# A change to a kernel

A Trainium2 kernel in raw Bass. Each change is traced through the code before it is run; then its result is given, and at the end why.

## The inputs

From the reference program:

~~~python
kernel_name = 'mk_conv_preact_d2_conv_nchw256_r2_909901'
_drawn_inputs = setup_inputs
def setup_inputs(seed: int=0):
    np.random.seed(seed)
    _w = jnp.asarray
    def _rec_inputs():
        import jax
        import jax.numpy as jnp
        _gk = jax.random.key(seed)
        x = -0.000125 + 0.9999 * jax.random.normal(jax.random.fold_in(_gk, 1), (2, 128, 128, 128), jnp.float32)
        return x
    x = _rec_inputs()
    def _L0_conv_setup():
        import jax, jax.numpy as jnp
        import numpy as np
        DIM = 128
        NUM_HEADS = 16
        WS = 8
        key = jax.random.key(seed)
        ks = jax.random.split(key, 6)
        B, C, H, W = (2, DIM, 128, 128)
        std = 1.0 / np.sqrt(C)
        x = jax.random.normal(ks[0], (B, C, H, W), dtype=jnp.float32)
        ac_w = jax.random.normal(ks[1], (C,), dtype=jnp.float32) * std
        ac_b = jax.random.normal(ks[2], (C,), dtype=jnp.float32) * 0.01
        qkv_w = jax.random.normal(ks[3], (3 * C, C), dtype=jnp.float32) * std
        proj_w = jax.random.normal(ks[4], (C, C), dtype=jnp.float32) * std
        proj_b = jax.random.normal(ks[5], (C,), dtype=jnp.float32) * 0.01
        return {'x': x, 'ac_w': ac_w, 'ac_b': ac_b, 'qkv_w': qkv_w, 'proj_w': proj_w, 'proj_b': proj_b}
    _L0_conv_all = _L0_conv_setup()
    _L0_conv_in = {k: v for k, v in _L0_conv_all.items() if k in ('ac_w', 'ac_b', 'qkv_w', 'proj_w', 'proj_b')}
    del _L0_conv_all
    def _L1_conv_setup():
        import jax, jax.numpy as jnp
        import numpy as np
        key = jax.random.key(seed)
        k1, k2, k3 = jax.random.split(key, 3)
        B, C, H, Wd = (16, 128, 56, 56)
        inp = jax.random.normal(k1, (B, C, H, Wd), dtype=jnp.float32)
        W = jax.random.normal(k2, (C, C, 3, 3), dtype=jnp.float32) / np.sqrt(C * 9)
        bias = jax.random.uniform(k3, (C, 1, 1), dtype=jnp.float32)
        return {'inp': inp, 'W': W, 'bias': bias}
    _L1_conv_all = _L1_conv_setup()
    _L1_conv_in = {k: v for k, v in _L1_conv_all.items() if k in ('W', 'bias')}
    del _L1_conv_all
    return {'x': x, 'L0_conv_ac_w': _L0_conv_in['ac_w'], 'L0_conv_ac_b': _L0_conv_in['ac_b'], 'L0_conv_qkv_w': _L0_conv_in['qkv_w'], 'L0_conv_proj_w': _L0_conv_in['proj_w'], 'L0_conv_proj_b': _L0_conv_in['proj_b'], 'L1_conv_W': _L1_conv_in['W'], 'L1_conv_bias': _L1_conv_in['bias']}
def setup_inputs(seed=0):
    import zlib
    import numpy as np
    out = dict(_drawn_inputs(seed))
    spreads = {}
    factors = {'L0_conv_ac_b': 40.345, 'L0_conv_proj_b': 5.661}
    for name, (base, spread) in spreads.items():
        noise = np.random.default_rng([zlib.crc32(name.encode()), seed]).standard_normal(out[name].shape)
        drawn = base * np.exp(spread * noise) if base else spread * noise
        out[name] = jnp.asarray(drawn.astype(out[name].dtype))
    for name, factor in factors.items():
        out[name] = (out[name] * factor).astype(out[name].dtype)
    return out
~~~

## The kernel

This version passes the check below. Parts that the changes do not touch are left out, as marked.

~~~python
from contextlib import ExitStack
import concourse.bass as bass
from concourse import mybir
F32 = mybir.dt.float32
F16 = mybir.dt.float16
ALU = mybir.AluOpType
ACT = mybir.ActivationFunctionType
AX = mybir.AxisListType
P = 128
BATCH = 2
C = 128
SIDE = 128
PIX = SIDE * SIDE
HEADS, HD, WS = 16, 8, 8
WIN = WS * WS
GROUPS, GC = 32, 4
EPS = 1e-5
UW = 8
UT = UW * WIN
# ... lines 20 to 33 stand in the diff
CONV_SCALE = 256.0
TINY = 1e-12
# ... lines 36 to 41 left out
ROW_TAPS = 3
MATS = PLANES * ROW_TAPS
LOADS = 8
# ... lines 45 to 58 stand in the diff
        w_hi = sb("w_hi", [P, 3, P], F16)
        w_lo = sb("w_lo", [P, 3, P], F16)
        pw = sb("pw", [P, P])
        c_hi = sb("c_hi", [P, MATS, P], F16)
        c_lo = sb("c_lo", [P, MATS, P], F16)
        ident = sb("ident", [P, P])
        share = sb("share", [P, P])
        vecs = sb("vecs", [P, 4])
        st = sb("st", [P, UNITS, 6])
        sc = sb("sc", [P, 24])
# ... lines 69 to 75 stand in the diff
            return work[:, at:at + n]
        aff = part(0, 512)
        gpre = part(512, 512)
        g32 = part(1024, 512)
        qk = part(1536, 1024).bitcast(F16).rearrange("p (s t) -> p s t", s=4)
        probs = part(2560, 2 * 1024).rearrange("p (s t) -> p s t", s=2)
        rec = [part(4608 + 32 * h, 32).rearrange("p (a e) -> p a e", e=2) for h in range(2)]
        o_n = [part(4672 + 256 * h, 256) for h in range(2)]
        o_t = part(5184, 512)
# ... lines 85 to 92 left out
        raw_proj = part(384, 128)
        raw_conv = part(640, C * TAPS).rearrange("p (i k) -> p i k", k=TAPS)
        mixed = part(1792, 2 * ROW_TAPS * C).rearrange("p (m k i) -> p m k i", m=2, k=ROW_TAPS)
        outer = part(2560, ROW_TAPS * C).rearrange("p (k i) -> p k i", k=ROW_TAPS)
        middle = part(2944, ROW_TAPS * C).rearrange("p (k i) -> p k i", k=ROW_TAPS)
        ones = work[0:2, 3328:3328 + P]
        ps = ctx.enter_context(nc.psum_tensor("ps", [P, 8, 512], F32))
# ... lines 100 to 106 stand in the diff
            names[name] = (s, per)
            return s
        aff_done = sem("aff_done"); gpre_done = sem("gpre_done"); g32_done = sem("g32_done")
        g_hi_done = sem("g_hi_done"); g_lo_done = sem("g_lo_done")
        q_done = sem("q_done"); k_done = sem("k_done"); v_done = sem("v_done")
        q_hi_done = sem("q_hi_done"); q_lo_done = sem("q_lo_done")
# ... lines 113 to 125 stand in the diff
        x_hi_done = sem("x_hi_done", PLANES); x_lo_done = sem("x_lo_done", PLANES)
        conv_done = sem("conv_done", PLANES); m0_out = sem("m0_out"); m1_out = sem("m1_out"); m2_out = sem("m2_out", 2)
        m3_out = sem("m3_out"); cadd_done = sem("cadd_done")
        out_done = sem("out_done", 16); next_in = sem("next_in", 16); nbn_done = sem("nbn_done")
        settled = sem("settled")
        w_in = sem("w_in"); x_in = [sem(f"x_in{i}") for i in range(LOADS)]; kept_done = sem("kept_done")
        pool_set = sem("pool_set"); pe_step = sem("pe_step"); act_step = sem("act_step")
        dve_step = sem("dve_step"); coef_ready = sem("coef_ready"); pads_zero = sem("pads_zero")
        aggr_done = sem("aggr_done"); gmean_done = sem("gmean_done"); dev_done = sem("dev_done")
        gvar_done = sem("gvar_done"); var_done = sem("var_done"); root_done = sem("root_done")
        amax_done = sem("amax_done"); diag_done = sem("diag_done"); scaled_done = sem("scaled_done")
# ... lines 137 to 139 left out
        def after(eng, s, unit, k=None):
            name = next(n for n, (h, _) in names.items() if h is s)
            per = names[name][1]
            eng.wait_ge(s, unit * per + (AHEAD * per + (per if k is None else k)))
            if eng is nc.sync:
                settle(eng)
        def settle(eng):
            eng.sem_inc(settled, 1)
        def pixels(u):
            return (u // ACROSS) * WS, (u % ACROSS) * UCOL
        block = ctx.enter_context(nc.Block())
        def iterations(eng, b, one, late=None):
# ... lines 152 to 167 stand in the diff
            with eng.Fori(0, (CUNITS - 4) // 2) as t:
                one(t * 2 + 2, 0, False, False)
                one(t * 2 + 3, 1, False, False)
            for t in range(CUNITS - 2, CUNITS):
                one(t, t % 2, False, t == CUNITS - 1)
        def peeled(i, k):
            return isinstance(i, int) and i == k
        def before_last(t):
            return 1 if peeled(t, CUNITS - 2) else 0
        def column(buf, s):
            return buf[:, :, s:s + SIDE - 1:2]
        def outputs(buf, s):
# ... lines 180 to 192 stand in the diff
            sp.dma_start(vecs[:, 3:4], conv_b.rearrange("c a b -> c (a b)")).then_inc(w_in, 16)
# ... lines 194 to 235 stand in the diff
                    after(sp, cadd_done, n)
                    after(sp, out_done, n - 1)
                    sp.dma_start(out[b, :, bass.ds(t * CROWS, CROWS), :], c_out[par][:, :, :]).then_inc(out_done, 16)
                def conv_one(t, par, top, bottom):
                    n = t + b * CUNITS
                    def refill(s, event):
                        sp.dma_start(img[:, bass.ds(s * CROWS, CROWS), :],
                                     x[b + 1, :, bass.ds(s * CROWS, CROWS), :]).then_inc(event, 16)
                    if b + 1 < BATCH and peeled(t, CUNITS - 2):
                        after(sp, cx_done, n + 1)
                        sp.wait_ge(kept_done, 2)
# ... lines 247 to 256 left out
                conv_units(sp, b, conv_one)
            after(sp, out_done, BATCH * CUNITS - 1)
        @block.gpsimd
        def _(pool):
            g = nc.gpsimd
            g.memset(ident[:, :], 0.0).then_inc(pool_set, 1)
            pool.wait_ge(pool_set, 1)
            g.memset(share[:, :], 1.0 / GC).then_inc(pool_set, 1)
# ... lines 265 to 308 stand in the diff
                        after(pool, res_done, n - 2)
                        g.tensor_tensor(here, here, res.rearrange("p (r c) -> p r c", r=WS), ALU.add).then_inc(x1_done, 1)
                def last_unit():
                    residual(CUNITS - 1, b * CUNITS - 1, 1, kept[1])
                iterations(pool, b, one, late=last_unit if b else None)
# ... lines 314 to 348 left out
        def _(act):
# ... lines 350 to 357 left out
            a.copy(w_hi[:, :, :], ps[:, 0, 0:3 * P].rearrange("p (t d) -> p t d", t=3)).then_inc(act_step, 1)
            act.wait_ge(pe_step, 4)
            a.copy(pw[:, :], ps[:, 1, 0:P]).then_inc(act_step, 1)
# ... lines 361 to 370 stand in the diff
                def one(i, m, on):
                    n = i + b * UNITS
                    def exps(d, p):
                        after(act, st_done, d, p + 1)
# ... lines 375 to 388 stand in the diff
                        after(act, q_done, n + 2)
                        after(act, q_sent, n + 1)
                        a.copy(qk[:, 1, :], ps[:, GA, :]).then_inc(q_hi_done, 1)
                    if "R" in on:
                        after(act, proj_done, n - 2)
                        after(act, x1_done, n - 3)
# ... lines 395 to 414 stand in the diff
                        row, col = pixels(i + 4)
                        if peeled(i, -4):
                            act.wait_ge(coef_ready, 2 * b + 1)
                            after(act, x_lo_done, b * CUNITS - 1)
# ... lines 419 to 437 stand in the diff
                    after(act, conv_done, n, 2)
                    after(act, out_done, n - 2)
                    a.activation(outputs(c_out[par], 1), ps[:, PLANES * par + 1, :], ACT.Identity,
                                 scale=ws[:, R_CONV:R_CONV + 1], bias=vecs[:, 3:4]).then_inc(m1_out, 1)
                def conv_one(t, par, top, bottom):
                    n = t + b * CUNITS
                    def normed(t, n, r0, r1):
                        after(act, even_planes, n - 1)
                        after(act, odd_planes, n - 1)
                        a.activation(cx[:, r0:r1, 1:1 + SIDE], img[:, bass.ds(t * CROWS - 1 + r0, r1 - r0), :],
                                     ACT.Identity, scale=cf[:, C_SLOPE:C_SLOPE + 1], bias=cf[:, C_OFF:C_OFF + 1]).then_inc(cx_done, 1)
                    def high(i, n):
                        after(act, (even_planes, odd_planes)[i % 2], n, i // 2 + 1)
                        after(act, conv_done, n - 1, i + 1)
                        a.copy(x_hi[:, i, :, :], plane[i]).then_inc(x_hi_done, 1)
# ... lines 453 to 469 left out
        def _(dve):
            v = nc.vector
            chain = [0]
            def link(ins):
# ... lines 474 to 485 stand in the diff
            link(v.reciprocal(ws[:, 6:8], am[:, 6:8]))
            for col, src, f in ((S_QKV, ws[:, 6:7], QKV_SCALE), (S_CONV, ws[:, 7:8], CONV_SCALE),
                                (R_QKV, am[:, 6:7], 1.0 / QKV_SCALE), (R_CONV, am[:, 7:8], 1.0 / CONV_SCALE)):
                link(v.tensor_scalar(ws[:, col:col + 1], src, f, None, ALU.mult))
            link(v.tensor_scalar(ws[:, 5:6], ws[:, R_QKV:R_QKV + 1], HD ** -0.5, None, ALU.mult))
# ... lines 491 to 502 left out
            for i in range(UNITS):
                if i % 4 == 0 and i <= 12:
                    if i == 0:
                        hi, lo, src = w_hi[:, :, :], w_lo[:, :, :], ps[:, 0, 0:3 * P]
                        dve.wait_ge(act_step, 1)
                    else:
                        j = i // 4 - 1
                        hi, lo, src = c_hi[:, 4 * j:4 * j + 4, :], c_lo[:, 4 * j:4 * j + 4, :], ps[:, 2 + j, :]
                        dve.wait_ge(act_step, 3 + j)
                    link(v.tensor_tensor(lo, src.rearrange("p (t d) -> p t d", d=P), hi, ALU.subtract))
                dve.wait_ge(x_in[i * LOADS // UNITS], 16)
                stats = v.bn_stats(st[:, i, :], flat[:, i * UT:(i + 1) * UT])
            link(stats)
            def norm(k):
# ... lines 517 to 526 left out
                v.tensor_scalar(gv, ps[:, NORM, 1:2], EPS, None, ALU.add).then_inc(var_done, 1)
# ... lines 528 to 535 left out
            for b in range(BATCH):
# ... lines 537 to 544 left out
                def one(i, m, on):
                    n = i + b * UNITS
                    def divide(d, h):
                        bank = ps[:, PV_B + h, 0:2 * HP * VC].rearrange("p (a c) -> p a c", c=VC)
                        after(dve, pv_done, d, 2 * h + 2)
                        v.reciprocal(rec[h], bank[:, :, 2 * HD:VC]).then_inc(rec_done, 1)
                        after(dve, rec_done, d, h + 1)
                        after(dve, ot_done, d - 1, h + 1)
                        v.tensor_tensor(o_n[h].rearrange("p (a e d) -> p a e d", e=2, d=HD),
                                        bank[:, :, 0:2 * HD].rearrange("p a (e d) -> p a e d", e=2),
                                        rec[h].unsqueeze(3).broadcast_to([P, 2 * HP, 2, HD]), ALU.mult).then_inc(o_done, 1)
                    def row_max(p):
# ... lines 557 to 564 stand in the diff
                    if "D" in on:
                        after(dve, m_hi_done, n)
                        v.scalar_tensor_tensor(out=m_pair[:, 1, :], in0=ps[0:PAIRS * HEADS, M_B, 0:P], scalar=1.0 / PAIR_MAX,
                                               in1=m_pair[:, 0, :], op0=ALU.mult, op1=ALU.subtract).then_inc(m_lo_done, 1)
# ... lines 569 to 584 stand in the diff
                    if "R" in on:
                        row, col = pixels(i - 2)
# ... lines 587 to 589 left out
                    if "C" in on:
                        row_max(3)
                    if "G" in on:
# ... lines 593 to 595 left out
                        v.scalar_tensor_tensor(out=gpre.rearrange("p (r c) -> p r c", r=WS),
# ... lines 597 to 599 left out
                                               op0=ALU.subtract, op1=ALU.mult).then_inc(gpre_done, 1)
# ... lines 601 to 618 left out
                def outputs_of(n, par, steps=(0, 1, 2, 3)):
                    for step in steps:
                        m, to, old, col, event = sums_of[step]
                        after(dve, (m1_out, m0_out, m0_out, m2_out)[step], n)
                        after(dve, conv_done, n, m + 1)
                        v.scalar_tensor_tensor(out=outputs(c_out[par], to), in0=ps[:, PLANES * par + m, :],
                                               scalar=ws[:, col:col + 1], in1=outputs(c_out[par], old),
                                               op0=ALU.mult, op1=ALU.add).then_inc(event, 1)
                def conv_one(t, par, top, bottom):
                    n = t + b * CUNITS
                    def even_plane(k, t, n):
# ... lines 630 to 637 left out
                        v.tensor_tensor(plane[2 * k], column(cx, a), column(cx, c), ALU.subtract).then_inc(even_planes, 1)
                    def low(i, n):
                        after(dve, x_hi_done, n, i + 1)
                        v.tensor_tensor(x_lo[:, i, :, :], plane[i], x_hi[:, i, :, :], ALU.subtract).then_inc(x_lo_done, 1)
# ... lines 642 to 681 left out
                if b + 1 < BATCH:
                    after(dve, nbn_done, CUNITS - 1)
# ... lines 684 to 690 stand in the diff
            t_.matmul(ps[:, 0, 0:2], ones[:, :], am[0:2, 4:6], start=True, stop=True).then_inc(pe_step, 1)
            pe.wait_ge(scaled_done, 1)
            for k in range(3):
                mm = t_.transpose(ps[:, 0, k * P:(k + 1) * P], raw_qkv[:, k, :], ident[:, :])
            mm.then_inc(pe_step, 1)
            mm = t_.transpose(ps[:, 1, 0:P], raw_proj, ident[:, :])
            mm.then_inc(pe_step, 1)
            pe.wait_ge(scaled_done, 2)
            for q in range(MATS):
                i, k = divmod(q, ROW_TAPS)
                src = mixed[:, i - 1, k, :] if i in (1, 2) else raw_conv[:, :, 3 * k + (0 if i == 0 else 2)]
                mm = t_.transpose(ps[:, 2 + q // 4, (q % 4) * P:(q % 4 + 1) * P], src, ident[:, :])
                if q % 4 == 3:
                    mm.then_inc(pe_step, 1)
            def norm_mean(k):
                pe.wait_ge(aggr_done, k + 1)
                t_.matmul(ps[:, NORM, 0:1], share[:, :], sc[:, 0:1], start=True, stop=True).then_inc(gmean_done, 1)
            def norm_variance(k):
                pe.wait_ge(dev_done, k + 1)
                t_.matmul(ps[:, NORM, 1:2], share[:, :], sc[:, 3:4], start=True, stop=True).then_inc(gvar_done, 1)
            def three(o, lhs_hi, lhs_lo, rhs_hi, rhs_lo, first=True, last=True):
                t_.matmul(o, lhs_hi, rhs_hi, start=first, stop=False)
                t_.matmul(o, lhs_lo, rhs_hi, start=False, stop=False)
                return t_.matmul(o, lhs_hi, rhs_lo, start=False, stop=last)
            norm_mean(0)
            norm_variance(0)
            for b in range(BATCH):
# ... lines 718 to 757 stand in the diff
                        after(pe, exp_done, d, p + 1)
                        if p == 0:
                            after(pe, v_out, d)
                        if p % 2 == 0:
                            after(pe, o_done, d - 1, p // 2 + 1)
                        if p == 2 and "D" in on:
                            after(pe, m_lo_done, d + 1)
# ... lines 765 to 773 stand in the diff
                        after(pe, o_done, d, h + 1)
                        for a in range(2):
                            mm = t_.transpose(ps[:, GA, h * 256 + a * P:h * 256 + a * P + P], o_n[h][:, a * P:a * P + P],
                                              ident[:, :])
                        mm.then_inc(ot_done, 1)
# ... lines 779 to 839 stand in the diff
                norm_variance(2 * b + 1)
                def conv_one(t, par, top, bottom):
                    n = t + b * CUNITS
                    for i in range(PLANES):
# ... lines 844 to 846 left out
                        for k in range(ROW_TAPS):
                            q = i * ROW_TAPS + k
                            mm = three(ps[:, bank, :], c_hi[:, q, :], c_lo[:, q, :],
                                       x_hi[:, i, k:k + CROWS, :], x_lo[:, i, k:k + CROWS, :],
                                       first=(k == 0), last=(k == ROW_TAPS - 1))
                        mm.then_inc(conv_done, 1)
# ... lines 853 to 876 left out
~~~

## The check

Each version is built for the chip and then run in the instruction-level simulator with its race detector on. The run must end, and the outputs must be finite and agree with the reference within bounds. A version can fail by a data race, a semaphore race, a deadlock, NaN or inf, wrong values, a read of memory that it has not written, or a refusal by the build. The simulator fills memory that was never written with NaN and refuses most reads of bytes that still belong to an earlier tile.

## Change 1, to the kernel above

~~~diff
--- before.py
+++ after.py
@@ -20,14 +20,16 @@
 UCOL = UW * WS
 ACROSS = SIDE // UCOL
 UNITS = PIX // UT
-HG, HJ = 4, 4
+HR, HG, HJ = 2, 4, 2
 PAIRS = UW // 2
 PARTS = 3
 ROWS = HJ * HD * PARTS
-MROWS = 2 * HJ
+HROWS = HD * PARTS
 HP = HEADS // 2
 VC = 2 * HD + 2
 BUFS = 3
+TWO = 2
+TURN = 6
 G_MAX = 6.0
 PAIR_MAX = 4096.0
 QKV_SCALE = PAIR_MAX / (G_MAX * C)
@@ -45,14 +47,15 @@
 AHEAD = 4
 def build(nc, x, ac_w, ac_b, qkv_w, proj_w, proj_b, conv_w, conv_b, out):
     stackd = nc.dram_tensor("stack_scratch", [BUFS, 2, P, PARTS, UT], F16, kind="Internal").ap()
-    maxd = nc.dram_tensor("max_scratch", [BUFS, PAIRS * HEADS, 2, P], F16, kind="Internal").ap()
     ctx = ExitStack()
     with ctx:
         def sb(name, shape, dt=F32):
             return ctx.enter_context(nc.sbuf_tensor(name, shape, dt))
         img = sb("img", [P, SIDE, SIDE])
-        q_stack = sb("q_stack", [P, BUFS, HG, UT], F16)
-        k_stack = sb("k_stack", [P, BUFS, HG, HJ, UT], F16)
+        q_pl = sb("q_pl", [P, TWO, HG, UT], F16)
+        k_bd = sb("k_bd", [P, TWO, HG, HJ, UT], F16)
+        k_pl = sb("k_pl", [P, TWO, HG, UT], F16)
+        q_bd = sb("q_bd", [P, TWO, HG, HJ, UT], F16)
         v_ext = sb("v_ext", [P, BUFS, UW, HP, VC])
         g_hi = sb("g_hi", [P, BUFS, UT], F16)
         g_lo = sb("g_lo", [P, BUFS, UT], F16)
@@ -69,7 +72,7 @@
         cf = sb("cf", [P, 12])
         am = sb("am", [P, 8])
         ws = sb("ws", [P, 8])
-        m_all = sb("m_all", [P, 2, HG, PAIRS, HJ])
+        m_all = sb("m_all", [P, 2, HEADS, PAIRS])
         m_pair = sb("m_pair", [PAIRS * HEADS, 2, P], F16)
         work = sb("work", [P, 8468])
         def part(at, n):
@@ -100,7 +103,6 @@
         S_B, ST_B, PV_B, GA, GB = 0, 2, 4, 6, 7
         M_B = PV_B + 1
         NORM = 0
-        mask4 = sb("mask4", [P, HJ])
         names = {}
         def sem(name, per=1):
             s = ctx.enter_context(nc.semaphore(name))
@@ -113,13 +115,14 @@
         k_hi_done = sem("k_hi_done"); k_lo_done = sem("k_lo_done")
         v_out = sem("v_out", 2)
         q_sent = sem("q_sent", 32); k_sent = sem("k_sent", 32)
-        q_in = sem("q_in", 16); k_in = sem("k_in", 64)
+        qc_in = sem("qc_in", 32); kc_in = sem("kc_in", 64)
+        qd_in = sem("qd_in", 64); kd_in = sem("kd_in", 32)
         s_done = sem("s_done", 4); max_done = sem("max_done", 4)
         mt_done = sem("mt_done"); m_hi_done = sem("m_hi_done"); m_lo_done = sem("m_lo_done")
-        m_sent = sem("m_sent", 16); m_in = sem("m_in", 16)
+        m_in = sem("m_in", 64)
         st_done = sem("st_done", 4); exp_done = sem("exp_done", 4); pv_done = sem("pv_done", 4)
         rec_done = sem("rec_done", 2); o_done = sem("o_done", 2)
-        ot_done = sem("ot_done", 2); ot_out = sem("ot_out", 2)
+        ot_done = sem("ot_done", 2); ot_out = sem("ot_out")
         proj_done = sem("proj_done"); res_done = sem("res_done"); x1_done = sem("x1_done")
         bn_done = sem("bn_done")
         cx_done = sem("cx_done"); even_planes = sem("even_planes", 2); odd_planes = sem("odd_planes", 2)
@@ -152,16 +155,16 @@
             def active(i):
                 return {s for s, lead in (("G", 4), ("H", 3), ("B", 2), ("C", 1), ("D", 0), ("E", -1), ("R", -2))
                         if 0 <= i + lead < UNITS}
-            first, turns = 2, (UNITS - 6) // BUFS
+            first, turns = 2, (UNITS - 6) // TURN
             for i in range(-4, first):
                 if i == -2 and late:
                     late()
-                one(i, i % BUFS, active(i))
+                one(i, i % TURN, active(i))
             with eng.Fori(0, turns) as t:
-                for k in range(BUFS):
-                    one(t * BUFS + (first + k), (first + k) % BUFS, active(first))
-            for i in range(first + turns * BUFS, UNITS + 2):
-                one(i, i % BUFS, active(i))
+                for k in range(TURN):
+                    one(t * TURN + (first + k), (first + k) % TURN, active(first))
+            for i in range(first + turns * TURN, UNITS + 2):
+                one(i, i % TURN, active(i))
         def conv_units(eng, b, one):
             one(0, 0, True, False)
             one(1, 1, False, False)
@@ -180,13 +183,15 @@
             return buf.rearrange("p r (c e) -> p (r c) e", e=2)[:, :, s]
         def v_heads(e):
             rows = slice(64 * e, 64 * e + 64)
-            return ps[rows, GB, :].rearrange("p (a d) -> p a d", d=HD)
+            return ps[rows, GA, :].rearrange("p (a d) -> p a d", d=HD)
         A_SLOPE, A_OFF, A_MEAN, C_SLOPE, C_OFF = 0, 1, 2, 3, 4
         S_QKV, S_CONV, R_QKV, R_CONV, R_EXP, R_RES, R_MINUS = 0, 1, 2, 3, 4, 5, 6
         @block.sync
         def _(sp):
             sp.dma_start(raw_qkv, qkv_w.rearrange("(t d) c -> d t c", t=3)).then_inc(w_in, 16)
-            sp.dma_start(raw_proj, proj_w).then_inc(w_in, 16)
+            for c in range(2):
+                sp.dma_start(raw_proj.rearrange("o (a j c d) -> o a j c d", j=HJ, c=2, d=HD)[:, :, :, c, :],
+                             proj_w.rearrange("o (a c j d) -> o a c j d", c=2, j=HJ, d=HD)[:, :, c, :, :]).then_inc(w_in, 16)
             sp.dma_start(raw_conv, conv_w.rearrange("o i h w -> o i (h w)")).then_inc(w_in, 16)
             for i, v in enumerate((ac_w, ac_b, proj_b)):
                 sp.dma_start(vecs[:, i:i + 1], v.rearrange("(c a) -> c a", a=1)).then_inc(w_in, 16)
@@ -194,42 +199,50 @@
             rows = SIDE // LOADS
             for i in range(LOADS):
                 sp.dma_start(img[:, rows * i:rows * i + rows, :], x[0, :, rows * i:rows * i + rows, :]).then_inc(x_in[i], 16)
-            sp.wait_ge(pool_set, 12)
-            sp.wait_ge(act_step, 9)
+            sp.wait_ge(pool_set, 10)
             for b in range(BATCH):
                 def one(i, m, on):
                     n = i + b * UNITS
-                    n_r = HD * PARTS
-                    def write(d, mb, which):
-                        lo, hi, into, sent = ((q_lo_done, q_hi_done, q_in, q_sent),
-                                              (k_lo_done, k_hi_done, k_in, k_sent))[which]
-                        after(sp, into, d - 1)
+                    def write(d, which):
+                        lo, hi, sent = ((q_lo_done, q_hi_done, q_sent), (k_lo_done, k_hi_done, k_sent))[which]
                         after(sp, lo, d)
                         after(sp, hi, d)
-                        to = stackd[mb, which]
+                        to = stackd[(m + 2) % BUFS, which]
                         sp.dma_start(to[:, 0:2, :], qk[:, 2 * which:2 * which + 2, :]).then_inc(sent, 16)
                         sp.dma_start(to[:, 2, :], qk[:, 1 + which, :]).then_inc(sent, 16)
+                    def plain(to, src, event):
+                        rows = src.rearrange("(r g a) s t -> r (a s) g t", r=HR, g=HG)
+                        for r in range(HR):
+                            sp.dma_start(to[64 * r:64 * r + ROWS, :, :], rows[r]).then_inc(event, 16)
+                    def spread(to, src, event):
+                        rows = src.rearrange("(r g j d) s t -> r j (d s) g t", r=HR, g=HG, j=HJ)
+                        for r in range(HR):
+                            for j in range(HJ):
+                                at = 64 * r + HROWS * j
+                                sp.dma_start(to[at:at + HROWS, :, j, :], rows[r, j]).then_inc(event, 16)
                     if "D" in on:
-                        after(sp, m_in, n - 1)
                         after(sp, m_hi_done, n)
                         after(sp, m_lo_done, n)
-                        sp.dma_start(maxd[m], m_pair[:, :, :]).then_inc(m_sent, 16)
-                        after(sp, m_sent, n)
-                        after(sp, st_done, n - BUFS)
-                        sp.dma_start(q_stack[ROWS:ROWS + MROWS, m, :, :].rearrange("r g (p t) -> r (g p) t", p=PAIRS),
-                                     maxd[m].rearrange("(a j) s t -> (j s) a t", j=HJ)).then_inc(m_in, 16)
+                        after(sp, st_done, n - TWO)
+                        for r in range(HR):
+                            for k in range(2):
+                                at = 64 * r + ROWS + k
+                                sp.dma_start(q_bd[at:at + 1, m % TWO, :, :, :].rearrange("o g j (p t) -> o (g j p) t", p=PAIRS),
+                                             m_pair[32 * r:32 * r + 32, k, :]).then_inc(m_in, 16)
                     if "B" in on:
-                        d, mb = n + 2, (m + 2) % BUFS
-                        k_rows = stackd[mb, 1].rearrange("(g j d) s t -> j (d s) g t", g=HG, j=HJ)
-                        write(d, mb, 0)
-                        write(d, mb, 1)
-                        after(sp, q_sent, d)
-                        after(sp, st_done, d - BUFS)
-                        sp.dma_start(q_stack[0:ROWS, mb, :, :],
-                                     stackd[mb, 0].rearrange("(g r) s t -> (r s) g t", g=HG)).then_inc(q_in, 16)
-                        after(sp, k_sent, d)
-                        for j in range(HJ):
-                            sp.dma_start(k_stack[n_r * j:n_r * j + n_r, mb, :, j, :], k_rows[j]).then_inc(k_in, 16)
+                        after(sp, qd_in, n - 1)
+                        after(sp, kd_in, n - 1)
+                        write(n + 2, 1)
+                        write(n + 2, 0)
+                        after(sp, k_sent, n + 2)
+                        after(sp, s_done, n)
+                        spread(k_bd[:, m % TWO, :, :, :], stackd[(m + 2) % BUFS, 1], kc_in)
+                        after(sp, q_sent, n + 2)
+                        plain(q_pl[:, m % TWO, :, :], stackd[(m + 2) % BUFS, 0], qc_in)
+                    if "C" in on:
+                        after(sp, st_done, n + 1 - TWO)
+                        spread(q_bd[:, (m + 1) % TWO, :, :, :], stackd[(m + 1) % BUFS, 0], qd_in)
+                        plain(k_pl[:, (m + 1) % TWO, :, :], stackd[(m + 1) % BUFS, 1], kd_in)
                 iterations(sp, b, one)
                 def store(t, par):
                     n = t + b * CUNITS
@@ -265,44 +278,37 @@
             pool.wait_ge(pool_set, 2)
             g.memset(ones[:, :], 1.0).then_inc(pool_set, 1)
             pool.wait_ge(pool_set, 3)
-            g.memset(mask4[ROWS:P, :], -PAIR_MAX).then_inc(pool_set, 1)
+            g.memset(m_all[:, 1, :, :], 0.0).then_inc(pool_set, 1)
             pool.wait_ge(pool_set, 4)
-            g.memset(m_all[:, 1, :, :, :], 0.0).then_inc(pool_set, 1)
-            pool.wait_ge(pool_set, 5)
             g.affine_select(out=ident[:, :], in_=ident[:, :], compare_op=ALU.not_equal, fill=1.0,
                             base=0, pattern=[[-1, P]], channel_multiplier=1).then_inc(pool_set, 1)
-            pool.wait_ge(pool_set, 6)
+            pool.wait_ge(pool_set, 5)
             sv = share[:, :].rearrange("p (a c) -> p a c", c=GC)
             g.affine_select(out=sv, in_=sv, compare_op=ALU.is_ge, fill=0.0,
                             base=0, pattern=[[-GC, GROUPS], [0, GC]], channel_multiplier=1).then_inc(pool_set, 1)
-            pool.wait_ge(pool_set, 7)
-            mv = mask4[ROWS:P, :]
-            g.affine_select(out=mv, in_=mv, compare_op=ALU.is_ge, fill=0.0,
-                            base=0, pattern=[[-2, HJ]], channel_multiplier=1).then_inc(pool_set, 1)
-            pool.wait_ge(pool_set, 8)
+            pool.wait_ge(pool_set, 6)
             g.affine_select(out=sv, in_=sv, compare_op=ALU.is_ge, fill=0.0,
                             base=GC - 1, pattern=[[GC, GROUPS], [0, GC]], channel_multiplier=-1).then_inc(pool_set, 1)
+            pool.wait_ge(pool_set, 7)
+            g.memset(k_bd[:, :, :, :, :].bitcast(F32), 0.0).then_inc(pool_set, 1)
+            pool.wait_ge(pool_set, 8)
+            g.memset(q_bd[:, :, :, :, :].bitcast(F32), 0.0).then_inc(pool_set, 1)
             pool.wait_ge(pool_set, 9)
-            g.affine_select(out=mv, in_=mv, compare_op=ALU.is_ge, fill=0.0,
-                            base=1, pattern=[[2, HJ]], channel_multiplier=-1).then_inc(pool_set, 1)
+            g.memset(k_pl[:, :, :, :], -PAIR_MAX).then_inc(pool_set, 1)
             pool.wait_ge(pool_set, 10)
-            g.memset(k_stack[:, :, :, :, :].bitcast(F32), 0.0).then_inc(pool_set, 1)
+            g.memset(v_ext[:, :, :, :, :], 0.0).then_inc(pool_set, 1)
             pool.wait_ge(pool_set, 11)
-            g.memset(q_stack[ROWS:P, :, :, :], 0.0).then_inc(pool_set, 1)
-            pool.wait_ge(pool_set, 12)
-            g.memset(v_ext[:, :, :, :, :], 0.0).then_inc(pool_set, 1)
-            pool.wait_ge(pool_set, 13)
             ve = v_ext[:, :, :, :, :].rearrange("p m w h v -> p (m w h) v")
             g.memset(ve[0:64, :, 2 * HD:2 * HD + 1], 1.0).then_inc(pool_set, 1)
-            pool.wait_ge(pool_set, 14)
+            pool.wait_ge(pool_set, 12)
             g.memset(ve[64:P, :, 2 * HD + 1:VC], 1.0).then_inc(pool_set, 1)
-            pool.wait_ge(pool_set, 15)
+            pool.wait_ge(pool_set, 13)
             for b in range(BATCH):
                 def one(i, m, on):
                     n = i + b * UNITS
                     if "H" in on:
                         after(pool, g_hi_done, n + 3)
-                        g.tensor_tensor(g_lo[:, m, :], g32, g_hi[:, m, :], ALU.subtract).then_inc(g_lo_done, 1)
+                        g.tensor_tensor(g_lo[:, m % BUFS, :], g32, g_hi[:, m % BUFS, :], ALU.subtract).then_inc(g_lo_done, 1)
                     if "R" in on:
                         row, col = pixels(i - 2)
                         here = img[:, bass.ds(row, WS), bass.ds(col, UCOL)]
@@ -361,10 +367,6 @@
             for j in range(MATS // 4):
                 act.wait_ge(pe_step, 5 + j)
                 a.copy(c_hi[:, 4 * j:4 * j + 4, :], ps[:, 2 + j, :].rearrange("p (t d) -> p t d", d=P)).then_inc(act_step, 1)
-            act.wait_ge(pool_set, 11)
-            for j in range(HJ):
-                rows = k_stack[ROWS:ROWS + MROWS, :, :, j, :].rearrange("p m g t -> p (m g) t")
-                a.activation(rows, rows, ACT.Identity, bias=mask4[ROWS:ROWS + MROWS, j:j + 1]).then_inc(act_step, 1)
             for b in range(BATCH):
                 root(2 * b)
                 act.preload_act_table_set("natural_log_exp_and_others")
@@ -375,14 +377,18 @@
                         after(act, pv_done, d, p - 1)
                         a.activation(probs[:, p % 2, :], ps[:, ST_B:ST_B + 2, :].rearrange("p w t -> p (w t)"), ACT.Exp,
                                      scale=ws[:, R_EXP:R_EXP + 1]).then_inc(exp_done, 1)
-                    def turned(d, h):
-                        after(act, ot_done, d, h + 1)
+                    def turned(d):
+                        after(act, ot_done, d)
                         after(act, proj_done, d - 1)
-                        a.copy(o_t[:, 256 * h:256 * h + 256], ps[:, GA, 256 * h:256 * h + 256]).then_inc(ot_out, 1)
+                        a.copy(o_t, ps[:, GA, :]).then_inc(ot_out, 1)
                     if "D" in on:
                         after(act, mt_done, n)
-                        after(act, m_sent, n - 1)
+                        after(act, m_in, n - 1)
                         a.mul(m_pair[:, 0, :], ps[0:PAIRS * HEADS, M_B, 0:P], 1.0 / PAIR_MAX).then_inc(m_hi_done, 1)
+                    if "B" in on:
+                        after(act, k_done, n + 2)
+                        after(act, k_sent, n + 1)
+                        a.copy(qk[:, 2, :], ps[:, GB, :]).then_inc(k_hi_done, 1)
                     if "E" in on:
                         exps(n - 1, 2)
                     if "B" in on:
@@ -395,20 +401,23 @@
                         a.activation(res.rearrange("p (y n x) -> p n y x", y=WS, n=UW),
                                      ps[:, GB, :].rearrange("p (n y x) -> p n y x", y=WS, n=UW), ACT.Identity,
                                      scale=ws[:, R_QKV:R_QKV + 1], bias=vecs[:, 2:3]).then_inc(res_done, 1)
+                    if "E" in on:
+                        exps(n - 1, 3)
                     if "B" in on:
-                        after(act, k_done, n + 2)
-                        after(act, k_sent, n + 1)
-                        a.copy(qk[:, 2, :], ps[:, GB, :]).then_inc(k_hi_done, 1)
-                    if "E" in on:
-                        exps(n - 1, 3)
+                        mb = (m + 2) % BUFS
+                        if peeled(i, -2) and b == 0:
+                            act.wait_ge(pool_set, 13)
+                        after(act, v_done, n + 2)
+                        after(act, pv_done, n + 2 - BUFS)
+                        for e in range(2):
+                            a.copy(v_ext[64 * e:64 * e + 64, mb, :, :, HD * e:HD * e + HD].rearrange("p w h d -> p (w h) d"),
+                                   v_heads(e)).then_inc(v_out, 1)
                     if "H" in on:
                         after(act, g32_done, n + 3)
                         after(act, v_done, n)
                         if peeled(i, -2) and b:
                             after(act, cadd_done, b * CUNITS - 1)
-                        a.copy(g_hi[:, m, :], g32).then_inc(g_hi_done, 1)
-                    if "E" in on:
-                        turned(n - 1, 0)
+                        a.copy(g_hi[:, m % BUFS, :], g32).then_inc(g_hi_done, 1)
                     if "D" in on:
                         exps(n, 0)
                     if "G" in on:
@@ -419,19 +428,10 @@
                         after(act, gpre_done, n + 3)
                         a.activation(aff.rearrange("p (r c) -> p r c", r=WS), img[:, bass.ds(row, WS), bass.ds(col, UCOL)],
                                      ACT.Identity, scale=cf[:, A_SLOPE:A_SLOPE + 1], bias=cf[:, A_OFF:A_OFF + 1]).then_inc(aff_done, 1)
-                    if "B" in on:
-                        mb = (m + 2) % BUFS
-                        if peeled(i, -2) and b == 0:
-                            act.wait_ge(pool_set, 15)
-                        after(act, v_done, n + 2)
-                        after(act, pv_done, n + 2 - BUFS)
-                        for e in range(2):
-                            a.copy(v_ext[64 * e:64 * e + 64, mb, :, :, HD * e:HD * e + HD].rearrange("p w h d -> p (w h) d"),
-                                   v_heads(e)).then_inc(v_out, 1)
                     if "D" in on:
                         exps(n, 1)
                     if "E" in on:
-                        turned(n - 1, 1)
+                        turned(n - 1)
                 iterations(act, b, one, late=(lambda: first_out(b * CUNITS - 1, 1)) if b else None)
                 root(2 * b + 1)
                 def first_out(n, par):
@@ -474,12 +474,12 @@
                 chain[0] += 1
                 ins.then_inc(dve_step, 1)
                 dve.wait_ge(dve_step, chain[0])
-            dve.wait_ge(w_in, 16 * 7)
+            dve.wait_ge(w_in, 16 * 8)
             v.tensor_reduce(am[:, 0:1], raw_qkv, AX.XY, ALU.max, apply_absolute_value=True).then_inc(amax_done, 1)
             v.tensor_reduce(am[:, 1:2], raw_conv, AX.XY, ALU.max, apply_absolute_value=True).then_inc(amax_done, 1)
             dve.wait_ge(pe_step, 1)
             link(v.tensor_reduce(am[0:2, 2:3], ps[0:2, 0, 0:P], AX.X, ALU.max))
-            dve.wait_ge(pool_set, 6)
+            dve.wait_ge(pool_set, 5)
             v.tensor_scalar(am[0:2, 4:6], ident[0:2, 0:2], am[0:2, 2:3], None, ALU.mult).then_inc(diag_done, 1)
             dve.wait_ge(pe_step, 2)
             link(v.tensor_scalar(am[:, 6:8], ps[:, 0, 0:2], TINY, None, ALU.max))
@@ -557,8 +557,8 @@
                         after(dve, s_done, n + 1, p + 1)
                         if p == 0:
                             after(dve, mt_done, n)
-                        v.tensor_reduce(m_all[:, 0, :, p, :],
-                                        ps[:, S_B:S_B + 2, :].rearrange("p h (g j k) -> p (h g) j k", g=2, k=WIN), AX.X,
+                        v.tensor_reduce(m_all[:, 0, :, p],
+                                        ps[:, S_B:S_B + 2, :].rearrange("p r (a k) -> p (r a) k", k=WIN), AX.X,
                                         ALU.max).then_inc(max_done, 1)
                     if peeled(i, 0) and b:
                         after(dve, out_done, b * CUNITS - 1)
@@ -569,16 +569,15 @@
                     if "C" in on:
                         row_max(0)
                     if "B" in on:
+                        after(dve, k_hi_done, n + 2)
+                        v.tensor_tensor(qk[:, 3, :], ps[:, GB, :], qk[:, 2, :], ALU.subtract).then_inc(k_lo_done, 1)
+                    if "E" in on:
+                        divide(n - 1, 0)
+                    if "B" in on:
                         after(dve, q_hi_done, n + 2)
                         v.tensor_tensor(qk[:, 0, :], ps[:, GA, :], qk[:, 1, :], ALU.subtract).then_inc(q_lo_done, 1)
-                    if "E" in on:
-                        divide(n - 1, 0)
                     if "C" in on:
                         row_max(1)
-                    if "B" in on:
-                        after(dve, k_hi_done, n + 2)
-                        v.tensor_tensor(qk[:, 3, :], ps[:, GB, :], qk[:, 2, :], ALU.subtract).then_inc(k_lo_done, 1)
-                    if "C" in on:
                         row_max(2)
                     if "E" in on:
                         divide(n - 1, 1)
@@ -684,7 +683,7 @@
         @block.tensor
         def _(pe):
             t_ = nc.tensor
-            pe.wait_ge(pool_set, 10)
+            pe.wait_ge(pool_set, 7)
             pe.wait_ge(amax_done, 2)
             t_.transpose(ps[0:2, 0, 0:P], am[:, 0:2], ident[:, :]).then_inc(pe_step, 1)
             pe.wait_ge(diag_done, 1)
@@ -718,40 +717,44 @@
                 def one(i, m, on):
                     n = i + b * UNITS
                     mb = (m + 2) % BUFS
-                    mc = (m + 1) % BUFS
                     me = (m - 1) % BUFS
                     def project(which, bank, event):
                         three(ps[:, bank, :], w_hi[:, which, :], w_lo[:, which, :],
                               g_hi[:, mb, :], g_lo[:, mb, :]).then_inc(event, 1)
                     def v_rows():
-                        r_hi, r_lo = (r[:, 2, :].rearrange("p (h e d) -> p e h d", e=2, d=HD) for r in (w_hi, w_lo))
+                        r_hi, r_lo = (r[:, 2, :].rearrange("p (a c x) -> p a c x", c=2, x=HJ * HD) for r in (w_hi, w_lo))
                         for w in range(UW):
                             tok = slice(w * WIN, (w + 1) * WIN)
                             l_hi, l_lo = g_hi[:, mb, tok], g_lo[:, mb, tok]
                             for k, (lhs, rhs) in enumerate(((l_hi, r_hi), (l_lo, r_hi), (l_hi, r_lo))):
                                 for e in range(2):
-                                    mm = t_.matmul(ps[64 * e:64 * e + 64, GB, tok], lhs, rhs[:, e, :, :],
+                                    mm = t_.matmul(ps[64 * e:64 * e + 64, GA, tok], lhs, rhs[:, :, e, :],
                                                    start=(k == 0), stop=(k == 2))
                         mm.then_inc(v_done, 1)
                     def scores(p):
                         after(pe, max_done, n + 1, p)
-                        for h in range(2):
-                            for gg in range(2):
-                                for w in range(2):
-                                    tok = slice((2 * p + w) * WIN, (2 * p + w + 1) * WIN)
-                                    mm = t_.matmul(ps[64 * w:64 * w + 64, S_B + h, gg * 256:gg * 256 + 256],
-                                                   q_stack[0:ROWS, mc, 2 * h + gg, tok],
-                                                   k_stack[0:ROWS, mc, 2 * h + gg, :, tok], start=True, stop=True)
+                        settle(pe)
+                        for g in range(HG):
+                            for w in range(2):
+                                tok = slice((2 * p + w) * WIN, (2 * p + w + 1) * WIN)
+                                for r in range(HR):
+                                    rows = slice(64 * r, 64 * r + ROWS)
+                                    mm = t_.matmul(ps[64 * w:64 * w + 64, S_B + r, g * P:g * P + P],
+                                                   q_pl[rows, (m + 1) % TWO, g, tok], k_bd[rows, (m + 1) % TWO, g, :, tok],
+                                                   start=True, stop=True)
                         mm.then_inc(s_done, 1)
                     def scores_t(d, md, p):
                         after(pe, exp_done, d, p)
+                        settle(pe)
                         for w in range(2):
                             tok = slice((2 * p + w) * WIN, (2 * p + w + 1) * WIN)
-                            for hp in range(HP):
-                                g, j = hp // 2, 2 * (hp % 2)
-                                for e in range(2):
-                                    mm = t_.matmul(ps[64 * e:64 * e + 64, ST_B + w, hp * WIN:(hp + 1) * WIN],
-                                                   k_stack[:, md, g, j + e, tok], q_stack[:, md, g, tok],
+                            for g in range(HG):
+                                h, c = g // 2, g % 2
+                                for r in range(HR):
+                                    rows = slice(64 * r, 64 * r + ROWS + 2)
+                                    at = w * 256 + h * P
+                                    mm = t_.matmul(ps[64 * c:64 * c + 64, ST_B + r, at:at + P],
+                                                   k_pl[rows, md % TWO, g, tok], q_bd[rows, md % TWO, g, :, tok],
                                                    start=True, stop=True)
                         mm.then_inc(st_done, 1)
                     def weigh(d, md, p):
@@ -765,9 +768,9 @@
                         for hp in range(HP):
                             col = (p % 2) * HP * VC + hp * VC
                             for w in range(2):
-                                at = w * HP * WIN + hp * WIN
+                                at = (hp // 4) * 512 + w * 256 + (hp % 4) * WIN
                                 mm = t_.matmul(ps[64 * w:64 * w + 64, PV_B + p // 2, col:col + VC],
-                                               probs[:, p % 2, at:at + WIN], v_ext[:, md, 2 * p + w, hp, :],
+                                               probs[:, p % 2, at:at + WIN], v_ext[:, md % BUFS, 2 * p + w, hp, :],
                                                start=True, stop=True)
                         mm.then_inc(pv_done, 1)
                     def turn(d, h):
@@ -779,61 +782,65 @@
                     def output(d):
                         after(pe, ot_out, d)
                         t_.matmul(ps[:, GB, :], pw[:, :], o_t, start=True, stop=True).then_inc(proj_done, 1)
-                    if "C" in on:
-                        after(pe, q_in, n + 1)
-                        after(pe, k_in, n + 1)
-                        scores(0)
-                    if "E" in on:
-                        weigh(n - 1, me, 1)
+                    me = (m - 1) % TURN
                     if "B" in on:
                         after(pe, g_lo_done, n + 2)
-                        after(pe, q_lo_done, n + 1)
-                        after(pe, ot_out, n - 2)
+                        after(pe, res_done, n - 3)
+                        if "R" not in on:
+                            after(pe, k_lo_done, n + 1)
                         if peeled(i, -2) and b:
                             after(pe, m3_out, b * CUNITS - 1)
+                        project(1, GB, k_done)
+                    if "C" in on:
+                        after(pe, qc_in, n + 1)
+                        after(pe, kc_in, n + 1)
+                        scores(0)
+                    if "E" in on:
+                        weigh(n - 1, me, 1)
+                        scores_t(n - 1, me, 2)
+                    if "B" in on:
+                        after(pe, v_out, n + 1)
+                        after(pe, ot_out, n - 2)
                         project(0, GA, q_done)
-                    if "E" in on:
-                        scores_t(n - 1, me, 2)
-                    if "R" in on:
-                        if "C" in on:
-                            after(pe, v_out, n + 1)
-                        output(n - 2)
                     if "C" in on:
                         scores(1)
                     if "E" in on:
                         weigh(n - 1, me, 2)
+                    if "R" in on:
+                        if "B" in on:
+                            after(pe, k_lo_done, n + 2)
+                        after(pe, res_done, n - 3)
+                        output(n - 2)
+                    if "E" in on:
+                        scores_t(n - 1, me, 3)
                     if "B" in on:
-                        after(pe, v_out, n + 1)
-                        after(pe, res_done, n - 2)
-                        project(1, GB, k_done)
-                    if "E" in on:
-                        scores_t(n - 1, me, 3)
-                        if "B" in on:
-                            after(pe, q_lo_done, n + 2)
-                        after(pe, ot_out, n - 2)
-                        turn(n - 1, 0)
+                        after(pe, q_lo_done, n + 2)
+                        v_rows()
                     if "C" in on:
                         scores(2)
                     if "E" in on:
                         weigh(n - 1, me, 3)
                     if "D" in on:
                         after(pe, m_in, n)
+                        after(pe, qd_in, n)
+                        after(pe, kd_in, n)
                         scores_t(n, m, 0)
-                    if "B" in on:
-                        after(pe, k_lo_done, n + 2)
-                        v_rows()
+                    if "E" in on:
+                        if "B" in on:
+                            after(pe, v_out, n + 2)
+                        after(pe, ot_out, n - 2)
+                        turn(n - 1, 0)
                     if "C" in on:
                         scores(3)
                     if "D" in on:
                         weigh(n, m, 0)
                         scores_t(n, m, 1)
                     if "E" in on:
-                        after(pe, ot_out, n - 1, 1)
                         turn(n - 1, 1)
                     if "C" in on:
                         after(pe, o_done, n - 1)
                         after(pe, max_done, n + 1)
-                        t_.transpose(ps[:, M_B, 0:P], m_all[:, :, :, :, :].rearrange("p e g a j -> p (e g a j)"),
+                        t_.transpose(ps[:, M_B, 0:P], m_all[:, :, :, :].rearrange("p e h a -> p (e h a)"),
                                      ident[:, :]).then_inc(mt_done, 1)
                 iterations(pe, b, one)
                 norm_mean(2 * b + 1)
~~~

### Trace

1. Hunks in order.
- Constants: `HJ` 4→2; `HR`, `HROWS`, `TWO=2`, `TURN=6` are new.
- Buffers: `q_stack`/`k_stack`/`maxd`/`mask4` go; `q_pl`, `k_bd`, `k_pl`, `q_bd` (two slots each) come; `m_all` is reshaped.
- Semaphores: `q_in`/`k_in`/`m_sent` go; `qc_in` 32, `kc_in` 64, `qd_in` 64, `kd_in` 32 come; `m_in` becomes 64; `ot_out` becomes 1.
- Loop: unrolled by 6. `v_heads` moves to GA. `raw_proj` is loaded by two DMAs.
- SP: new `plain`/`spread` copies, new waits. Pool: new memsets, renumbered.
- ACT, DVE, PE: order changes, V in GA, score layout by row half `r`.

2. Space. The old stacks took 12288 + 49152 = 61440 bytes per partition. The new four take 8192 + 16384 + 8192 + 16384 = 49152. It shrinks.

3. Loop indices. `UNITS` = 16384/512 = 32 and turns = 26//6 = 4. Peeled trips are -4..1, the loop covers 2..25, the tail 26..33. With m = i mod 6, both m%2 and m%3 agree with i. `me=(m-1)%TURN` at m=0 gives 5, slots 1 and 2, which fits unit -1. Batch 1 starts at n=32 with m from i=0: slot 0 of three was last unit 30. Any write of unit 32 follows its own projection, after all batch 0 work on PE. This closes.

4. Setup counts. `w_in` has qkv, proj twice, conv, three vectors and `conv_b`, so 8, matching `16 * 8`. Pool: ident 1, share 2, ones 3, m_all 4, ident 5, share 6 and 7, `k_bd` 8, `q_bd` 9, `k_pl` 10, `v_ext` 11, ones columns 12 and 13. SP waits 10, PE 7, DVE 5, ACT 13 before V. Is `k_pl` row 48 written before PE reads it? The memset is 10, SP waits 10, and PE waits `kd_in`. Closed.

5. Layout. `plain` puts (a s) at 64r + 3a + s with a = 8j+d, so 24j+3d+s; `spread` puts 3d+s at 64r+24j. They match, 48 rows. Rows 48 and 49 hold -4096 in `k_pl` and the hi/lo maximum in `q_bd`, which the DMA from `m_pair[32r:32r+32]` fills as (g j p), the transpose's (h a) order. Head = 8r+2g+j. Part products are q_lo·k_hi, q_hi·k_lo, q_hi·k_hi. The destination is `[1,32,128]` and the source `[32,128]`, equal element counts; the printed lines do not show whether the builder objects to the leading 1.

6. Values. `scores_t` writes head (2r+h)·4+2c+j to partition 64c, bank r, column 256w+128h+64j. `weigh` reads `(hp // 4) * 512 + w * 256 + (hp % 4) * WIN` with hp = 2a+j, a = 2r+h: same place. V is taken as (a c x) with e = c, so column hp is (a j). The output channel order (a j c d) equals the permuted `raw_proj`. Values hold.

7. Row tiles and banks. The Trainium skill's PSUM page says different row tiles must not write one bank at once. Here row half r writes only `S_B + r` or `ST_B + r`, so each has its own bank. GA: q waits `v_out n+1` and `ot_out n-2`; `v_rows` waits `q_lo_done n+2`; `turn` 0 waits `v_out n+2`. GB: k waits `res_done n-3`. At i=2, R is on and that wait is empty; is k of unit 3 read out? `v_rows` in trip 1 waited `q_lo_done` 3, and DVE performs `k_lo` before `q_lo`; the Vector queue is FIFO. Output waits `k_lo_done n+2`. Closed.

8. Deadlock. In trip n PE issues k, scores 0, weigh 1, scores_t 2, q, scores 1, weigh 2, output, scores_t 3, V, scores 2, weigh 3. ACT follows with k_hi, exps 2, q_hi, res, exps 3, V copies; `pv_done n-1` comes before `turn` needs `v_out`. DVE: row_max 0, k_lo, divide 0, q_lo, row_max 1 and 2, divide 1. Each wait points to an earlier item. `turned(n-1)` waits both turns, and neither turn waits it. No cycle appears.

9. Slot reuse. `k_bd`/`q_pl` for n+2 wait `s_done n`; `q_bd`/`k_pl` for n+1 wait `st_done n-1`. The max rows wait `st_done n-2`. DRAM slot (n+2)%3 was unit n-1's, with `qd_in n-1`, `kd_in n-1` waited. Addresses are guarded provided those waits mean what they say.

10. Do the semaphores mean that? `m_in`: unit n is issued after `m_hi_done n`, and ACT waits `m_in n-1` before it. Ordered. `kc_in`/`qc_in`: unit n+3 is issued in trip n+1 after `q_lo_done n+3`. PE projects q of n+3 after `scores(0)` of n+2, which waited `qc_in` and `kc_in` of n+2. Ordered. The old `after(sp, into, d - 1)` could go for these.

11. `qd_in`/`kd_in`: trip n issues unit n+1 after `after(sp, st_done, n + 1 - TWO)`. Is unit n's count complete by then? The B wait covers only n-1. `st_done n-1` ends at `scores_t(n-1, 3)`, which PE issues before `after(pe, qd_in, n)`. `q_lo_done n+2` also comes from a projection before that PE wait. `s_done n` belongs to trip n-1. So nothing on these semaphores puts unit n+1's increments behind PE's wait for unit n.

12. Numbers. Trip -1 issues unit 0's four spreads: `qd_in` should go 256→320. Trip 0 waits `qd_in` unit -1 (256, already met), `s_done` 0, the q/k events of unit 2 and `st_done` -1 (already met), then issues unit 1, up to 384. PE in trip 0 waits `qd_in` ≥ 320. Unit 1's increments may fill the count for a missing one of unit 0. The same holds in each middle trip. In trip n SP's own wait on `qd_in n-1` sits with unit n's increments already issued.

13. Is there other ordering? SP waits `k_sent`/`q_sent` of later DMAs between the two issues. The DMA page says an increment is a strongly ordered write behind earlier writes of that SDMA engine, and a 128-partition copy uses 16 engines. That could order the data physically. The page also says completion is not FIFO per issuing engine, and asks for one semaphore per in-flight slot. A detector that follows semaphore edges gets no edge from `q_sent` to `qd_in`. The store keeps `after(sp, out_done, n - 1)` with two output buffers, and the loads use eight `x_in`, which fits such a rule.

14. `settle(pe)` adds a second incrementer of `settled`, but no printed line waits on it. Some lines are left out.

15. Forecast. Layout, slots, banks and waits hold. The first weak point is trip 0: PE's wait on `qd_in` 0 can be met by unit 1's DMAs. A semaphore race is the likely result; the remaining doubt is whether the detector credits same-queue completion.

Verdict before the run: it fails with a semaphore race (chance of passing: 36 in 100).

### Result

The version failed with a semaphore race.

~~~text
SemaphoreRace: SP (I-173) increments semaphore 117:qd_in from 320 to 336 and is not ordered after PE (I-7164)'s wait for it >= 320, which can be met by SP (I-127) (incremented it to 272), SP (I-128) (incremented it to 288), SP (I-129) (incremented it to 304), SP (I-130) (incremented it to 320) and also by SP (I-128) (incremented it to 288), SP (I-129) (incremented it to 304), SP (I-130) (incremented it to 320) and this update: on hardware the wait may pass after either.
~~~

## Trying a fix

Steps 11 and 12 found this. SP (I-173) is unit 1's first `qd_in` increment, 320 to 336; PE (I-7164) waits for unit 0's 320. SP must wait for unit n's `qd_in` before issuing unit n+1. `kd_in` has the same slip.

~~~diff
--- before.py
+++ after.py
@@ -231,6 +231,4 @@
                                              m_pair[32 * r:32 * r + 32, k, :]).then_inc(m_in, 16)
                     if "B" in on:
-                        after(sp, qd_in, n - 1)
-                        after(sp, kd_in, n - 1)
                         write(n + 2, 1)
                         write(n + 2, 0)
@@ -241,4 +239,6 @@
                         plain(q_pl[:, m % TWO, :, :], stackd[(m + 2) % BUFS, 0], qc_in)
                     if "C" in on:
+                        after(sp, qd_in, n)
+                        after(sp, kd_in, n)
                         after(sp, st_done, n + 1 - TWO)
                         spread(q_bd[:, (m + 1) % TWO, :, :, :], stackd[(m + 1) % BUFS, 0], qd_in)
~~~

Unit n+1's increments now follow those that PE's wait for unit n counts, on both semaphores. The moved waits still precede the DRAM slot's reuse: trip n-1 waits for unit n-1 before trip n writes unit n+2. SP waits only for copies issued a trip earlier, so no cycle is added, and no count changes. `m_in`, `qc_in` and `kc_in` looked ordered; a second fault hidden by this early stop is the main doubt. Chance of passing: 76 in 100.

The patched version passed the check.

The run confirms that one full count of `qd_in` and `kd_in` per unit suffices; it was not run on a chip. The patch cures the fault. It gives up the overlap of two units' copies on one semaphore, and no run tested the `kd_in` wait alone. "SP must wait for unit n's `qd_in`" is too strong: an increment ordered after PE's wait for unit n is safe too. The sentence on the DRAM slot holds inside a batch only. In batch 1's trip -1, SP writes unit 33 to slot 1, last used by unit 31, before its own waits for unit 31. That write is safe because it waits `k_lo_done` of unit 33, whose projection follows PE's waits for unit 31.

## Why change 1 failed

The rule: an increment that a wait did not count is safe when it is ordered after that wait, or after the increments that the wait counted. The message states the danger: different sets of increments can meet one wait. Before the change, `after(sp, into, d - 1)` held each new unit behind the previous unit's full count.

A chip is exposed too, though this was not run. The Trainium skill's DMA page warns that two DMAs in flight on one semaphore can pass a wait early, and that HWDGE posts 16 − k at once. Strongly ordered `q_sent` writes may shield trips with B, but trip 30 has none.

The trace in hindsight. The forecast was right, and by the true cause. Steps 11 and 12 decided it, and the 256, 320 and 384 of step 12 recount exactly. Step 3 says too much in "Any write of unit 32 follows its own projection": `g_hi` and `g_lo` of unit 32 are written before that projection. Their slot is safe because ACT has by then waited `v_done` of batch 0's last units for the V copies, and Pool waits `g_hi_done`. Step 9 says too much in "DRAM slot (n+2)%3 was unit n-1's": the slot is `(m + 2) % BUFS`, so in batch 1 units 32, 33 and 34 take the slots of units 30, 31 and 29. The waits for unit n-1 do not cover units 30 and 31 there. The projections of units 32 and 33, which come after PE's waits for those units, do. Step 13's doubt is settled for `qd_in`: there the detector does not order the increments by `q_sent` completing later. That step did not look at trip 30, where B is off and no stack write lies between the two units. Step 10's order for `kc_in`/`qc_in` holds: the patched version leaves their waits as they were, and it passed. Step 5's doubt over the leading 1 is settled, since the build went through. Step 14 rested partly on left-out lines.

To carry over. When a change moves DMAs to a new semaphore, check that the issuer waits for the previous batch's full count, or for something that follows the consumer's wait, before it issues the next batch. A wait that lags one unit too far leaves two batches able to fill one count, unless something else orders them.
